# Seeding the vector engine's finishing semaphores in the prologue and shifting the matching wait thresholds, in the two-layer CIN and top-MLP kernel

A Trainium2 kernel in raw Bass, reviewed for correctness before it was run.

## The reference

~~~python
import numpy as np
import jax
import jax.numpy as jnp
def _softmax(x, axis=-1):
    return jax.nn.softmax(x, axis=axis)
def _gelu(x):
    return jax.nn.gelu(x, approximate=True)
def _silu(x):
    return jax.nn.silu(x)
def _sigmoid(x):
    return jax.nn.sigmoid(x)
def _layernorm(x, axis=-1, eps=1e-05):
    m = jnp.mean(x, axis=axis, keepdims=True)
    v = jnp.var(x, axis=axis, keepdims=True)
    return (x - m) / jnp.sqrt(v + eps)
def _scatter_add(tgt, idx, src, axis=0):
    return tgt.at[idx].add(src)
def _segment_sum(src, seg, n):
    return jax.ops.segment_sum(src, seg, n)
kernel_name = 'mk_dlrm_tower_d1_rec_r8_d115a5'
def setup_inputs(seed: int=0):
    np.random.seed(seed)
    _w = jnp.asarray
    def _rec_inputs():
        import jax
        import jax.numpy as jnp
        _tk = jax.random.key(seed)
        dense_ctx = jax.random.normal(jax.random.fold_in(_tk, 190), (2048, 16), jnp.float32)
        ids = jnp.stack([jax.random.randint(jax.random.fold_in(_tk, 200 + f), (2048,), 0, v, jnp.int32) for f, v in enumerate([125000, 1250, 1250, 1000, 125000, 1250, 1000, 1000, 1000, 12500, 1000, 125000, 12500, 12500, 125000, 125000, 1000, 12500, 125000, 125000, 1250, 1000, 1000, 1000, 12500, 12500, 12500, 12500, 125000, 1000, 1250, 125000, 125000, 1000, 125000, 125000, 125000, 125000, 12500])], axis=1)
        tbl_0 = 0.05 * jax.random.normal(jax.random.fold_in(_tk, 500 + 0), (125000, 16), jnp.float32)
        tbl_1 = 0.05 * jax.random.normal(jax.random.fold_in(_tk, 500 + 1), (1250, 16), jnp.float32)
        tbl_2 = 0.05 * jax.random.normal(jax.random.fold_in(_tk, 500 + 2), (1250, 16), jnp.float32)
        tbl_3 = 0.05 * jax.random.normal(jax.random.fold_in(_tk, 500 + 3), (1000, 16), jnp.float32)
        tbl_4 = 0.05 * jax.random.normal(jax.random.fold_in(_tk, 500 + 4), (125000, 16), jnp.float32)
        tbl_5 = 0.05 * jax.random.normal(jax.random.fold_in(_tk, 500 + 5), (1250, 16), jnp.float32)
        tbl_6 = 0.05 * jax.random.normal(jax.random.fold_in(_tk, 500 + 6), (1000, 16), jnp.float32)
        tbl_7 = 0.05 * jax.random.normal(jax.random.fold_in(_tk, 500 + 7), (1000, 16), jnp.float32)
        tbl_8 = 0.05 * jax.random.normal(jax.random.fold_in(_tk, 500 + 8), (1000, 16), jnp.float32)
        tbl_9 = 0.05 * jax.random.normal(jax.random.fold_in(_tk, 500 + 9), (12500, 16), jnp.float32)
        tbl_10 = 0.05 * jax.random.normal(jax.random.fold_in(_tk, 500 + 10), (1000, 16), jnp.float32)
        tbl_11 = 0.05 * jax.random.normal(jax.random.fold_in(_tk, 500 + 11), (125000, 16), jnp.float32)
        tbl_12 = 0.05 * jax.random.normal(jax.random.fold_in(_tk, 500 + 12), (12500, 16), jnp.float32)
        tbl_13 = 0.05 * jax.random.normal(jax.random.fold_in(_tk, 500 + 13), (12500, 16), jnp.float32)
        tbl_14 = 0.05 * jax.random.normal(jax.random.fold_in(_tk, 500 + 14), (125000, 16), jnp.float32)
        tbl_15 = 0.05 * jax.random.normal(jax.random.fold_in(_tk, 500 + 15), (125000, 16), jnp.float32)
        tbl_16 = 0.05 * jax.random.normal(jax.random.fold_in(_tk, 500 + 16), (1000, 16), jnp.float32)
        tbl_17 = 0.05 * jax.random.normal(jax.random.fold_in(_tk, 500 + 17), (12500, 16), jnp.float32)
        tbl_18 = 0.05 * jax.random.normal(jax.random.fold_in(_tk, 500 + 18), (125000, 16), jnp.float32)
        tbl_19 = 0.05 * jax.random.normal(jax.random.fold_in(_tk, 500 + 19), (125000, 16), jnp.float32)
        tbl_20 = 0.05 * jax.random.normal(jax.random.fold_in(_tk, 500 + 20), (1250, 16), jnp.float32)
        tbl_21 = 0.05 * jax.random.normal(jax.random.fold_in(_tk, 500 + 21), (1000, 16), jnp.float32)
        tbl_22 = 0.05 * jax.random.normal(jax.random.fold_in(_tk, 500 + 22), (1000, 16), jnp.float32)
        tbl_23 = 0.05 * jax.random.normal(jax.random.fold_in(_tk, 500 + 23), (1000, 16), jnp.float32)
        tbl_24 = 0.05 * jax.random.normal(jax.random.fold_in(_tk, 500 + 24), (12500, 16), jnp.float32)
        tbl_25 = 0.05 * jax.random.normal(jax.random.fold_in(_tk, 500 + 25), (12500, 16), jnp.float32)
        tbl_26 = 0.05 * jax.random.normal(jax.random.fold_in(_tk, 500 + 26), (12500, 16), jnp.float32)
        tbl_27 = 0.05 * jax.random.normal(jax.random.fold_in(_tk, 500 + 27), (12500, 16), jnp.float32)
        tbl_28 = 0.05 * jax.random.normal(jax.random.fold_in(_tk, 500 + 28), (125000, 16), jnp.float32)
        tbl_29 = 0.05 * jax.random.normal(jax.random.fold_in(_tk, 500 + 29), (1000, 16), jnp.float32)
        tbl_30 = 0.05 * jax.random.normal(jax.random.fold_in(_tk, 500 + 30), (1250, 16), jnp.float32)
        tbl_31 = 0.05 * jax.random.normal(jax.random.fold_in(_tk, 500 + 31), (125000, 16), jnp.float32)
        tbl_32 = 0.05 * jax.random.normal(jax.random.fold_in(_tk, 500 + 32), (125000, 16), jnp.float32)
        tbl_33 = 0.05 * jax.random.normal(jax.random.fold_in(_tk, 500 + 33), (1000, 16), jnp.float32)
        tbl_34 = 0.05 * jax.random.normal(jax.random.fold_in(_tk, 500 + 34), (125000, 16), jnp.float32)
        tbl_35 = 0.05 * jax.random.normal(jax.random.fold_in(_tk, 500 + 35), (125000, 16), jnp.float32)
        tbl_36 = 0.05 * jax.random.normal(jax.random.fold_in(_tk, 500 + 36), (125000, 16), jnp.float32)
        tbl_37 = 0.05 * jax.random.normal(jax.random.fold_in(_tk, 500 + 37), (125000, 16), jnp.float32)
        tbl_38 = 0.05 * jax.random.normal(jax.random.fold_in(_tk, 500 + 38), (12500, 16), jnp.float32)
        _rk = jax.random.fold_in(_tk, 7)
        W_top1 = 0.0693375 * jax.random.normal(jax.random.fold_in(_tk, 801), (208, 512), jnp.float32)
        W_top2 = 0.0441942 * jax.random.normal(jax.random.fold_in(_tk, 802), (512, 256), jnp.float32)
        W_top3 = 0.0625 * jax.random.normal(jax.random.fold_in(_tk, 803), (256, 1), jnp.float32)
        b_top1 = jnp.zeros((512,), jnp.float32)
        b_top2 = jnp.zeros((256,), jnp.float32)
        return (dense_ctx, ids, tbl_0, tbl_1, tbl_2, tbl_3, tbl_4, tbl_5, tbl_6, tbl_7, tbl_8, tbl_9, tbl_10, tbl_11, tbl_12, tbl_13, tbl_14, tbl_15, tbl_16, tbl_17, tbl_18, tbl_19, tbl_20, tbl_21, tbl_22, tbl_23, tbl_24, tbl_25, tbl_26, tbl_27, tbl_28, tbl_29, tbl_30, tbl_31, tbl_32, tbl_33, tbl_34, tbl_35, tbl_36, tbl_37, tbl_38, W_top1, b_top1, W_top2, b_top2, W_top3)
    dense_ctx, ids, tbl_0, tbl_1, tbl_2, tbl_3, tbl_4, tbl_5, tbl_6, tbl_7, tbl_8, tbl_9, tbl_10, tbl_11, tbl_12, tbl_13, tbl_14, tbl_15, tbl_16, tbl_17, tbl_18, tbl_19, tbl_20, tbl_21, tbl_22, tbl_23, tbl_24, tbl_25, tbl_26, tbl_27, tbl_28, tbl_29, tbl_30, tbl_31, tbl_32, tbl_33, tbl_34, tbl_35, tbl_36, tbl_37, tbl_38, W_top1, b_top1, W_top2, b_top2, W_top3 = _rec_inputs()
    def _L0_rec_setup():
        import jax, jax.numpy as jnp
        import numpy as np
        B, F, D = (512, 39, 16)
        L0, L1 = (128, 128)
        H1 = L0 // 2
        def _cin_layer(h, h0, W, b):
            z = jnp.einsum('bhd,bmd->bhmd', h, h0)
            z = z.reshape(z.shape[0], -1, z.shape[-1])
            y = jnp.einsum('oc,bcd->bod', W, z) + b[None, :, None]
            return jax.nn.relu(y)
        key = jax.random.key(seed)
        k0, k1, k2, k3, k4 = jax.random.split(key, 5)
        x = jax.random.normal(k0, (B, F, D), dtype=jnp.float32)
        W0 = jax.random.normal(k1, (L0, F * F), dtype=jnp.float32) * 0.02
        b0 = jnp.zeros((L0,), dtype=jnp.float32)
        W1 = jax.random.normal(k2, (L1, H1 * F), dtype=jnp.float32) * 0.02
        b1 = jnp.zeros((L1,), dtype=jnp.float32)
        return {'x': x, 'W0': W0, 'b0': b0, 'W1': W1, 'b1': b1}
    _L0_rec_all = _L0_rec_setup()
    _L0_rec_in = {k: v for k, v in _L0_rec_all.items() if k in ('W0', 'b0', 'W1', 'b1')}
    del _L0_rec_all
    return {'dense_ctx': dense_ctx, 'ids': ids, 'tbl_0': tbl_0, 'tbl_1': tbl_1, 'tbl_2': tbl_2, 'tbl_3': tbl_3, 'tbl_4': tbl_4, 'tbl_5': tbl_5, 'tbl_6': tbl_6, 'tbl_7': tbl_7, 'tbl_8': tbl_8, 'tbl_9': tbl_9, 'tbl_10': tbl_10, 'tbl_11': tbl_11, 'tbl_12': tbl_12, 'tbl_13': tbl_13, 'tbl_14': tbl_14, 'tbl_15': tbl_15, 'tbl_16': tbl_16, 'tbl_17': tbl_17, 'tbl_18': tbl_18, 'tbl_19': tbl_19, 'tbl_20': tbl_20, 'tbl_21': tbl_21, 'tbl_22': tbl_22, 'tbl_23': tbl_23, 'tbl_24': tbl_24, 'tbl_25': tbl_25, 'tbl_26': tbl_26, 'tbl_27': tbl_27, 'tbl_28': tbl_28, 'tbl_29': tbl_29, 'tbl_30': tbl_30, 'tbl_31': tbl_31, 'tbl_32': tbl_32, 'tbl_33': tbl_33, 'tbl_34': tbl_34, 'tbl_35': tbl_35, 'tbl_36': tbl_36, 'tbl_37': tbl_37, 'tbl_38': tbl_38, 'W_top1': W_top1, 'b_top1': b_top1, 'W_top2': W_top2, 'b_top2': b_top2, 'W_top3': W_top3, 'L0_rec_W0': _L0_rec_in['W0'], 'L0_rec_b0': _L0_rec_in['b0'], 'L0_rec_W1': _L0_rec_in['W1'], 'L0_rec_b1': _L0_rec_in['b1']}
def reference(dense_ctx, ids, tbl_0, tbl_1, tbl_2, tbl_3, tbl_4, tbl_5, tbl_6, tbl_7, tbl_8, tbl_9, tbl_10, tbl_11, tbl_12, tbl_13, tbl_14, tbl_15, tbl_16, tbl_17, tbl_18, tbl_19, tbl_20, tbl_21, tbl_22, tbl_23, tbl_24, tbl_25, tbl_26, tbl_27, tbl_28, tbl_29, tbl_30, tbl_31, tbl_32, tbl_33, tbl_34, tbl_35, tbl_36, tbl_37, tbl_38, W_top1, b_top1, W_top2, b_top2, W_top3, L0_rec_W0, L0_rec_b0, L0_rec_W1, L0_rec_b1):
    import jax
    import jax.numpy as jnp
    def _L0_rec_ref(x, W0, b0, W1, b1):
        import jax, jax.numpy as jnp
        import numpy as np
        B, F, D = (512, 39, 16)
        L0, L1 = (128, 128)
        H1 = L0 // 2
        def _cin_layer(h, h0, W, b):
            z = jnp.einsum('bhd,bmd->bhmd', h, h0)
            z = z.reshape(z.shape[0], -1, z.shape[-1])
            y = jnp.einsum('oc,bcd->bod', W, z) + b[None, :, None]
            return jax.nn.relu(y)
        h0 = x
        y0 = _cin_layer(h0, h0, W0, b0)
        next_hidden, direct0 = (y0[:, :H1, :], y0[:, H1:, :])
        direct1 = _cin_layer(next_hidden, h0, W1, b1)
        result = jnp.sum(jnp.concatenate([direct0, direct1], axis=1), axis=-1)
        return result
    e = jnp.stack([tbl_0[ids[:, 0]], tbl_1[ids[:, 1]], tbl_2[ids[:, 2]], tbl_3[ids[:, 3]], tbl_4[ids[:, 4]], tbl_5[ids[:, 5]], tbl_6[ids[:, 6]], tbl_7[ids[:, 7]], tbl_8[ids[:, 8]], tbl_9[ids[:, 9]], tbl_10[ids[:, 10]], tbl_11[ids[:, 11]], tbl_12[ids[:, 12]], tbl_13[ids[:, 13]], tbl_14[ids[:, 14]], tbl_15[ids[:, 15]], tbl_16[ids[:, 16]], tbl_17[ids[:, 17]], tbl_18[ids[:, 18]], tbl_19[ids[:, 19]], tbl_20[ids[:, 20]], tbl_21[ids[:, 21]], tbl_22[ids[:, 22]], tbl_23[ids[:, 23]], tbl_24[ids[:, 24]], tbl_25[ids[:, 25]], tbl_26[ids[:, 26]], tbl_27[ids[:, 27]], tbl_28[ids[:, 28]], tbl_29[ids[:, 29]], tbl_30[ids[:, 30]], tbl_31[ids[:, 31]], tbl_32[ids[:, 32]], tbl_33[ids[:, 33]], tbl_34[ids[:, 34]], tbl_35[ids[:, 35]], tbl_36[ids[:, 36]], tbl_37[ids[:, 37]], tbl_38[ids[:, 38]]], axis=1)
    z = _L0_rec_ref(e, L0_rec_W0, L0_rec_b0, L0_rec_W1, L0_rec_b1)
    z = z.reshape(z.shape[0], -1)
    h = jnp.concatenate([z, dense_ctx], axis=1)
    h = jnp.maximum(h @ W_top1 + b_top1, 0.0)
    h = jnp.maximum(h @ W_top2 + b_top2, 0.0)
    y = h @ W_top3
    return y
_drawn_inputs = setup_inputs
def setup_inputs(seed=0):
    import zlib
    import numpy as np
    out = dict(_drawn_inputs(seed))
    spreads = {'b_top1': (0.0, 0.8),
     'b_top2': (0.0, 0.35),
     'L0_rec_b0': (0.0, 0.1),
     'L0_rec_b1': (0.0, 0.1)}
    factors = {'tbl_0': 8.0,
     'tbl_1': 8.0,
     'tbl_2': 8.0,
     'tbl_3': 8.0,
     'tbl_4': 8.0,
     'tbl_5': 8.0,
     'tbl_6': 8.0,
     'tbl_7': 8.0,
     'tbl_8': 8.0,
     'tbl_9': 8.0,
     'tbl_10': 8.0,
     'tbl_11': 8.0,
     'tbl_12': 8.0,
     'tbl_13': 8.0,
     'tbl_14': 8.0,
     'tbl_15': 8.0,
     'tbl_16': 8.0,
     'tbl_17': 8.0,
     'tbl_18': 8.0,
     'tbl_19': 8.0,
     'tbl_20': 8.0,
     'tbl_21': 8.0,
     'tbl_22': 8.0,
     'tbl_23': 8.0,
     'tbl_24': 8.0,
     'tbl_25': 8.0,
     'tbl_26': 8.0,
     'tbl_27': 8.0,
     'tbl_28': 8.0,
     'tbl_29': 8.0,
     'tbl_30': 8.0,
     'tbl_31': 8.0,
     'tbl_32': 8.0,
     'tbl_33': 8.0,
     'tbl_34': 8.0,
     'tbl_35': 8.0,
     'tbl_36': 8.0,
     'tbl_37': 8.0,
     'tbl_38': 8.0,
     'L0_rec_W0': 8.0,
     'L0_rec_W1': 3.707}
    for name, (base, spread) in spreads.items():
        noise = np.random.default_rng([zlib.crc32(name.encode()), seed]).standard_normal(out[name].shape)
        drawn = base * np.exp(spread * noise) if base else spread * noise
        out[name] = jnp.asarray(drawn.astype(out[name].dtype))
    for name, factor in factors.items():
        out[name] = (out[name] * factor).astype(out[name].dtype)
    return out
~~~

## The kernel before

This version passed the check below.

~~~python
from contextlib import ExitStack
import numpy as np
import concourse.bass as bass
from concourse import mybir
F32 = mybir.dt.float32
F32R = mybir.dt.float32r
BF16 = mybir.dt.bfloat16
I32 = mybir.dt.int32
ALU = mybir.AluOpType
ACT = mybir.ActivationFunctionType
AX_X = mybir.AxisListType.X
B, F, D = 2048, 39, 16
P = 128
BT = B // P
DG = 4
G = D // DG
NT = BT * G
C = DG * P
H0 = 64
PARTS = 3
KX = PARTS * F
NPAIR = F * (F - 1) // 2
NSQ = NPAIR + F
Q_FULL = NSQ // P
Q_REST = NSQ - Q_FULL * P
NQ = Q_FULL + 1
NP1 = (F + 1) // 2
N1, N2, DENSE = 512, 256, 16
ORDER = [("q", 0), ("q", 1), ("p", 0), ("p", 1), ("p", 2), ("q", 2), ("p", 3), ("p", 4), ("q", 3),
         ("p", 5), ("p", 6), ("p", 7), ("x", 0), ("p", 8), ("p", 9)]
HEAD = [("x", 0), ("x", 1), ("q", 0), ("q", 1), ("q", 2), ("q", 3)]
J, JH = len(ORDER), len(HEAD)
LAG = 4
NB = 3
NZ = 6
assert J * G % NB == 0 and J * G % NZ == 0 and JH % NB == 0 and JH % NZ == 0
QJ = [n for n, j in enumerate(ORDER) if j[0] == "q"]
PJ = [n for n, j in enumerate(ORDER) if j[0] == "p"]
XJ = ORDER.index(("x", 0))
GATHER_AT = list(range(13))
assert len(GATHER_AT) * 3 == F
SPLIT_AT = 5
Y0_AT = QJ[-1] + LAG + 1
Y1_AT = LAG
def lo_on_pool(r, job):
    return job in ([("p", 1), ("p", 5), ("p", 8)] if r != 2 else
                   [("q", 1), ("p", 1), ("p", 3), ("q", 3), ("p", 6), ("p", 8)])
GATHER_AFTER = ("p", 8)
assert lo_on_pool(2, GATHER_AFTER)
def t_has_gathers(t):
    return not isinstance(t, int) or t < NT - 7
def lo_count(r, pool, upto=J):
    return sum(1 for j in ORDER[:upto] if j[0] != "x" and lo_on_pool(r, j) == pool)
def kind_count(kind, upto=J):
    return sum(1 for j in ORDER[:upto] if j[0] == kind)
LO_POOL = [lo_count(r, True) for r in range(G)]
LO_DVE = [lo_count(r, False) for r in range(G)]
ZJ = J - 1
ZH_ = JH - 2
def exists(t, kind):
    return not isinstance(t, int) or t < NT - {"p": 0, "q": 1, "x": 2}[kind]
def missing(t, n, kinds, chosen=lambda job: True):
    if not isinstance(t, int):
        return 0
    return sum(1 for u in range(NT - 2, t + 1) for j in ORDER[:n + 1 if u == t else J]
               if j[0] in kinds and not exists(u, j[0]) and chosen(j))
def bcast_done(t, n):
    if n < 0:
        return bcast_done(t - 1, n + J)
    return t * J + (JH + n + 1 - missing(t, n, "qx"))
def main_done(t, n):
    if n < 0:
        return main_done(t - 1, n + J)
    return t * ZJ + (ZH_ + n + 1 - kind_count("x", n + 1) - missing(t, n, "q"))
def prods_done(t, n):
    if n < 0:
        return prods_done(t - 1, n + J)
    return t * (NP1 // 2) + kind_count("p", n + 1)
hi_done = main_done
def lo_done(t, bt, r, n, pool):
    each = LO_POOL if pool else LO_DVE
    base = 0 if pool else ZH_
    lack = missing(t, n, "q", lambda job: lo_on_pool(G - 1, job) == pool)
    return bt * sum(each) + (base + sum(each[:r]) + lo_count(r, pool, n + 1) - lack)
def pair_runs():
    at, out = 0, []
    for h in range(F - 1):
        out.append((h, at))
        at += F - 1 - h
    return out
def selections():
    sel = np.zeros((F, (NQ + NP1) * P), np.float32)
    for h, at in pair_runs():
        for m in range(h + 1, F):
            sel[h, at + m - h - 1] = sel[m, at + m - h - 1] = 1
    for h in range(F):
        sel[h, NPAIR + h] = 1
    rest = sel[:, Q_FULL * P:NSQ].copy()
    sel[:, NSQ:NSQ + Q_REST] = rest
    for k in range(NP1):
        for j in range(2):
            sel[min(2 * k + j, F - 1), (NQ + k) * P + j * H0:(NQ + k) * P + (j + 1) * H0] = 1
    return np.tile(sel, (PARTS, 1))
def dlrm_cin_tower(nc, dense, ids, tables, wt1, bt1, wt2, bt2, wt3, w0, b0, w1, b1,
                   sel_d, identb_d, identf_d, out):
    with ExitStack() as ctx:
        def sb(name, shape, dt, where=ctx):
            return where.enter_context(nc.sbuf_tensor(name, shape, dt))
        def sem(name):
            return ctx.enter_context(nc.semaphore(name))
        sel = sb("sel", [KX, (NQ + NP1) * P], BF16)
        identb = sb("identb", [P, P], BF16)
        identf = sb("identf", [P, P], F32)
        idx = sb("idx", [P, F], I32)
        xg = sb("xg", [P, F, D], F32)
        res1 = sb("res1", [P, F, D], F32)
        res2 = sb("res2", [P, F, D], F32)
        xs = sb("xs", [P, PARTS, F, D], BF16)
        xt = sb("xt", [KX, 4, C], BF16)
        y2 = sb("y2", [P, 2, C], F32)
        qh = sb("qh", [P, NQ, P], F32R)
        ql = sb("ql", [P, NQ, P], F32R)
        ph = sb("ph", [P, NP1, P], F32R)
        pl = sb("pl", [P, NP1, P], F32R)
        acc0 = sb("acc0", [P, C], F32)
        acc1 = sb("acc1", [P, C], F32)
        tmp0 = sb("tmp0", [P, C // 2], F32)
        tmp1 = sb("tmp1", [P, C // 2], F32)
        bias0 = sb("bias0", [P, 1], F32)
        bias1 = sb("bias1", [P, 1], F32)
        nb0 = sb("nb0", [P, 1], F32)
        nb1 = sb("nb1", [P, 1], F32)
        db0 = sb("db0", [P, 1], F32)
        db1 = sb("db1", [P, 1], F32)
        hta = sb("hta", [P, B], F32)
        htb = sb("htb", [P, B], F32)
        wa = sb("wa", [P, N1], F32)
        wb = sb("wb", [P, N1], F32)
        w2s = sb("w2s", [P, N1 // P, N2], F32)
        w3s = sb("w3s", [P, N2 // P], F32)
        bt1s = sb("bt1s", [P, N1 // P], F32)
        bt2s = sb("bt2s", [P, N2 // P], F32)
        dn = sb("dn", [P, BT, DENSE], F32)
        h1 = sb("h1", [P, N1 // P, C], F32)
        h2 = sb("h2", [P, N2 // P, C], F32)
        ys = sb("ys", [1, B], F32)
        with ExitStack() as scratch:
            w0s = sb("w0s", [P, F * F], F32, scratch)
            w1s = sb("w1s", [P, H0 * F], F32, scratch)
            pk = sb("pk", [P, NQ * P], F32, scratch)
            rsum = sb("rsum", [P, 3, F], F32, scratch)
            pkh = sb("pkh", [P, NQ * P], F32R, scratch)
            pkl = sb("pkl", [P, NQ * P], F32R, scratch)
            w1h = sb("w1h", [P, F, H0], F32R, scratch)
            w1l = sb("w1l", [P, F, H0], F32R, scratch)
            lastp = sb("lastp", [P, 2, P], F32, scratch)
            lastq = sb("lastq", [P, 2, P], F32, scratch)
        z = sb("z", [P, NZ, 2 * C], F32)
        zh = sb("zh", [P, NZ, 2 * C], F32R)
        zl = sb("zl", [P, NZ, 2 * C], F32R)
        bb = ctx.enter_context(nc.psum_tensor("bb", [P, NB, 2 * C], F32))
        y0p = ctx.enter_context(nc.psum_tensor("y0p", [P, C], F32))
        y1p = ctx.enter_context(nc.psum_tensor("y1p", [P, C], F32))
        s_w0 = sem("s_w0")
        s_w1 = sem("s_w1")
        s_const = sem("s_const")
        s_small = sem("s_small")
        s_top = sem("s_top")
        s_ids = sem("s_ids")
        s_gather = sem("s_gather")
        s_prep = sem("s_prep")
        s_wsplit = sem("s_wsplit")
        s_turn = sem("s_turn")
        s_turned_a = sem("s_turned_a")
        s_turned_v = sem("s_turned_v")
        s_zero = sem("s_zero")
        s_bias = sem("s_bias")
        s_part = sem("s_part")
        s_res = sem("s_res")
        s_bcast = sem("s_bcast")
        s_xt = sem("s_xt")
        s_sq = sem("s_sq")
        s_prod = sem("s_prod")
        s_hi = sem("s_hi")
        s_lod = sem("s_lod")
        s_lop = sem("s_lop")
        s_main = sem("s_main")
        s_y2 = sem("s_y2")
        s_acc0 = sem("s_acc0")
        s_acc1 = sem("s_acc1")
        s_half0 = sem("s_half0")
        s_half1 = sem("s_half1")
        s_ht0 = sem("s_ht0")
        s_ht1 = sem("s_ht1")
        s_m1 = sem("s_m1")
        s_m2 = sem("s_m2")
        s_m3 = sem("s_m3")
        s_a1 = sem("s_a1")
        s_a2 = sem("s_a2")
        s_a3 = sem("s_a3")
        s_out = sem("s_out")
        w1v = w1s[:, :].rearrange("o (h m) -> o m h", h=H0)
        w0v = w0s[:, :].rearrange("o (h m) -> o h m", h=F)
        NTURN_Q = 2 * NQ
        turns = []
        for k in range(NP1 - 1):
            turns += [(w1h[:, 2 * k:2 * k + 2, :].rearrange("o m h -> o (m h)"), ph[:, k, :]), (w1l[:, 2 * k:2 * k + 2, :].rearrange("o m h -> o (m h)"), pl[:, k, :])]
        turns += [(lastp[:, 0, :], ph[:, NP1 - 1, :]), (lastp[:, 1, :], pl[:, NP1 - 1, :])]
        for c in range(NQ - 1):
            turns += [(pkh[:, c * P:(c + 1) * P], qh[:, c, :]), (pkl[:, c * P:(c + 1) * P], ql[:, c, :])]
        turns += [(lastq[:, 0, :], qh[:, NQ - 1, :]), (lastq[:, 1, :], ql[:, NQ - 1, :])]
        TG = 2 * C // P
        groups = [turns[i:i + TG] for i in range(0, len(turns), TG)]
        NG = len(groups)
        def chunks(job):
            kind, n = job
            if kind == "q":
                return [2 * n, 2 * n + 1] if n < Q_FULL // 2 else [NQ - 1]
            return [2 * n, 2 * n + 1]
        def wide(job):
            return len(chunks(job)) * C
        block = ctx.enter_context(nc.Block())
        @block.sync
        def _(sp):
            sp.dma_start(idx[:, :], ids[0:P, :]).then_inc(s_ids, 16)
            sp.dma_start(w1s[:, :], w1).then_inc(s_w1, 16)
            sp.dma_start(w0s[:, :], w0).then_inc(s_w0, 16)
            sp.dma_start(identf[:, :], identf_d).then_inc(s_const, 16)
            sp.dma_start(identb[:, :], identb_d).then_inc(s_const, 16)
            sp.dma_start(sel[:, :], sel_d).then_inc(s_const, 16)
            sp.dma_start(bias0[:, :], b0.rearrange("(p a) -> p a", a=1)).then_inc(s_small, 16)
            sp.dma_start(bias1[:, :], b1.rearrange("(p a) -> p a", a=1)).then_inc(s_small, 16)
            sp.dma_start(bt1s[:, :], bt1.rearrange("(k p) -> p k", p=P),
                         allow_slow_non_contiguous=True).then_inc(s_small, 16)
            sp.dma_start(bt2s[:, :], bt2.rearrange("(k p) -> p k", p=P),
                         allow_slow_non_contiguous=True).then_inc(s_small, 16)
            sp.dma_start(w3s[:, :], wt3.rearrange("(k p) a -> p (k a)", p=P),
                         allow_slow_non_contiguous=True).then_inc(s_small, 16)
            sp.dma_start(dn[:, :, :], dense.rearrange("(t p) n -> p t n", p=P)).then_inc(s_top, 16)
            sp.dma_start(wa[:, :], wt1[H0:H0 + P, :]).then_inc(s_top, 16)
            sp.dma_start(w2s[:, :, :], wt2.rearrange("(k p) n -> p k n", p=P)).then_inc(s_top, 16)
            sp.wait_ge(s_zero, 2)
            sp.dma_start(wb[H0:P, :], wt1[0:H0, :]).then_inc(s_top, 16)
            sp.dma_start(wb[0:DENSE, :], wt1[H0 + P:H0 + P + DENSE, :]).then_inc(s_top, 16)
            with sp.Fori(1, BT) as b:
                sp.wait_ge(s_gather, b * (16 * F))
                sp.dma_start(idx[:, :], ids[bass.ts(b, P), :]).then_inc(s_ids, 16)
            sp.wait_ge(s_a3, G)
            sp.dma_start(out.rearrange("b a -> a b"), ys[:, :]).then_inc(s_out, 16)
            sp.wait_ge(s_out, 16)
        @block.gpsimd
        def _(pool):
            def gather(f):
                pool.indirect_dma_start(xg[:, f, :], None, tables[f],
                                        bass.IndirectOffsetOnAxis(idx[:, f:f + 1], 0)).then_inc(s_gather, 16)
            def remainders(b):
                pool.wait_ge(s_part, b * 3 + 1)
                pool.tensor_tensor(res1[:, :, :], xg[:, :, :], xs[:, 0, :, :], ALU.subtract).then_inc(s_res, 1)
                pool.wait_ge(s_part, b * 3 + 2)
                pool.wait_ge(s_res, b * 2 + 1)
                pool.tensor_tensor(res2[:, :, :], res1[:, :, :], xs[:, 1, :, :], ALU.subtract).then_inc(s_res, 1)
            def slot(t, bt, r, more):
                for n, job in enumerate(ORDER):
                    if r != 2 and n in GATHER_AT and more:
                        gather((r + 1) % G * len(GATHER_AT) + GATHER_AT.index(n))
                    if r == 2 and n == SPLIT_AT and more:
                        remainders(bt + 1)
                    if job[0] != "x" and exists(t, job[0]) and lo_on_pool(r, job):
                        i = (JH + r * J + n) % NZ
                        w = wide(job)
                        if r == 2 and job == GATHER_AFTER and t_has_gathers(t):
                            pool.wait_ge(s_ids, bt * 16 + 48)
                            pool.wait_ge(s_res, bt * 2 + 4)
                        pool.wait_ge(s_hi, hi_done(t, n))
                        pool.tensor_tensor(zl[:, i, 0:w], z[:, i, 0:w], zh[:, i, 0:w].bitcast(F32),
                                           ALU.subtract).then_inc(s_lop, 1)
            pool.wait_ge(s_ids, 16)
            for f in range(F):
                gather(f)
            remainders(0)
            pool.wait_ge(s_ids, 32)
            pool.wait_ge(s_res, 2)
            for f in range(len(GATHER_AT)):
                gather(f)
            slot(0, 0, 0, True)
            with pool.Fori(0, BT - 2) as b:
                for r in (1, 2, 3):
                    slot(b * G + r, b, r, True)
                slot(b * G + G, b + 1, 0, True)
            for t in range(NT - 7, NT):
                slot(t, t // G, t % G, t < NT - 5)
        @block.scalar
        def _(act):
            def parts(b, last_turn):
                act.wait_ge(s_gather, b * (16 * F) + 16 * F)
                if last_turn is not None:
                    act.wait_ge(s_bcast, last_turn)
                act.activation(xs[:, 0, :, :], xg[:, :, :], ACT.Copy).then_inc(s_part, 1)
                act.wait_ge(s_res, b * 2 + 1)
                act.activation(xs[:, 1, :, :], res1[:, :, :], ACT.Copy).then_inc(s_part, 1)
                act.wait_ge(s_res, b * 2 + 2)
                act.activation(xs[:, 2, :, :], res2[:, :, :], ACT.Copy).then_inc(s_part, 1)
            def take_xt(i, u, ready):
                act.wait_ge(s_bcast, ready)
                act.activation(xt[:, u, :], bb[0:KX, i % NB, 0:C // 2].bitcast(BF16), ACT.Copy)\
                   .then_inc(s_xt, 1)
            def squares(i, w, ready):
                act.wait_ge(s_bcast, ready)
                act.activation(z[:, i % NZ, 0:w], bb[:, i % NB, 0:w], ACT.Square).then_inc(s_sq, 1)
                act.activation(zh[:, i % NZ, 0:w], bb[:, i % NB, 0:w], ACT.Square).then_inc(s_hi, 1)
            def hidden(t, before, u):
                act.wait_ge(s_main, before)
                act.activation(y2[0:H0, u, :], y0p[0:H0, :], ACT.Relu, bias=bias0[0:H0, :])
                act.activation(y2[H0:P, u, :], y0p[0:H0, :], ACT.Relu, bias=bias0[0:H0, :]).then_inc(s_y2, 1)
            def slot(t, bt, r, first=False):
                for n, job in enumerate(ORDER):
                    i = JH + r * J + n
                    if job[0] == "x" and exists(t, "x"):
                        take_xt(i, (r + 2) % 4, bcast_done(t, n))
                    if job[0] == "q" and exists(t, "q"):
                        act.wait_ge(s_main, ZH_ if first and n < NZ else main_done(t, n - NZ))
                        squares(i, wide(job), bcast_done(t, n))
                    if job[0] == "p":
                        w = wide(job)
                        act.wait_ge(s_prod, prods_done(t, n))
                        act.activation(zh[:, i % NZ, 0:w], z[:, i % NZ, 0:w], ACT.Copy).then_inc(s_hi, 1)
                    if r == 2 and n == SPLIT_AT and exists(t, "x"):
                        parts(bt + 1, bcast_done(t, XJ - J))
                    if n == Y0_AT and exists(t, "q"):
                        act.wait_ge(s_prod, prods_done(t, -1))
                        hidden(t, main_done(t, QJ[-1]), (r + 1) % 2)
            act.wait_ge(s_w1, 16)
            act.activation(w1h[:, :, :], w1v, ACT.Copy).then_inc(s_wsplit, 1)
            act.wait_ge(s_prep, 3)
            act.activation(pkh[:, :], pk[:, :], ACT.Copy, scale=0.5).then_inc(s_wsplit, 1)
            for g in range(0, NG, 2):
                act.wait_ge(s_turn, g + 1)
                for j, (_, dst) in enumerate(groups[g]):
                    last = act.activation(dst, bb[:, g % NB, j * P:(j + 1) * P], ACT.Copy)
                last.then_inc(s_turned_a, 1)
            parts(0, None)
            for n, job in enumerate(HEAD):
                if job[0] == "x":
                    take_xt(n, job[1], n + 1)
                else:
                    squares(n, wide(job), n + 1)
            hidden(-1, ZH_, 0)
            slot(0, 0, 0, first=True)
            with act.Fori(0, BT - 2) as b:
                for r in (1, 2, 3):
                    slot(b * G + r, b, r)
                slot(b * G + G, b + 1, 0)
            for t in range(NT - 7, NT):
                slot(t, t // G, t % G)
            for g in range(G):
                for k in range(N1 // P):
                    act.wait_ge(s_m1, g * (N1 // P) + k + 1)
                    if g and k == 0:
                        act.wait_ge(s_m2, g * (N2 // P))
                    act.activation(h1[:, k, :], bb[:, k % NB, 0:C], ACT.Relu, bias=bt1s[:, k:k + 1])\
                       .then_inc(s_a1, 1)
                for k in range(N2 // P):
                    act.wait_ge(s_m2, g * (N2 // P) + k + 1)
                    if g and k == 0:
                        act.wait_ge(s_m3, g)
                    act.activation(h2[:, k, :], bb[:, k, C:2 * C], ACT.Relu, bias=bt2s[:, k:k + 1])\
                       .then_inc(s_a2, 1)
                act.wait_ge(s_m3, g + 1)
                act.activation(ys[:, g * C:(g + 1) * C], y0p[0:1, :], ACT.Copy).then_inc(s_a3, 1)
        @block.vector
        def _(dve):
            def low(i, w, ready):
                dve.wait_ge(s_hi, ready)
                dve.tensor_tensor(zl[:, i % NZ, 0:w], z[:, i % NZ, 0:w], zh[:, i % NZ, 0:w].bitcast(F32),
                                  ALU.subtract).then_inc(s_lod, 1)
            def direct0(u, bt, r, ready):
                dve.wait_ge(s_main, ready)
                y = y0p[H0:P, :]
                if r == 0:
                    if not (isinstance(u, int) and u == 0):
                        dve.wait_ge(s_half0, bt)
                    dve.tensor_scalar(acc0[H0:P, :], y, nb0[H0:P, :], None, ALU.max).then_inc(s_acc0, 1)
                else:
                    dve.wait_ge(s_acc0, u)
                    dve.scalar_tensor_tensor(out=acc0[H0:P, :], in0=y, scalar=nb0[H0:P, :],
                                             in1=acc0[H0:P, :], op0=ALU.max, op1=ALU.add).then_inc(s_acc0, 1)
            def direct1(u, bt, r, ready):
                dve.wait_ge(s_main, ready)
                if r == 0:
                    if not (isinstance(u, int) and u == 0):
                        dve.wait_ge(s_half1, bt)
                    dve.tensor_scalar(acc1[:, :], y1p[:, :], nb1[:, :], None, ALU.max).then_inc(s_acc1, 1)
                else:
                    dve.wait_ge(s_acc1, u)
                    dve.scalar_tensor_tensor(out=acc1[:, :], in0=y1p[:, :], scalar=nb1[:, :],
                                             in1=acc1[:, :], op0=ALU.max, op1=ALU.add).then_inc(s_acc1, 1)
            def finish(bt, rows, acc, tmp, db, ht, s_acc, s_half, s_ht):
                dve.wait_ge(s_acc, bt * G + G)
                if not (isinstance(bt, int) and bt == 0):
                    dve.wait_ge(s_ht, bt)
                dve.tensor_tensor(tmp[rows, :], acc[rows, 0:C // 2], acc[rows, C // 2:C], ALU.add).then_inc(s_half, 1)
                dve.wait_ge(s_half, bt + 1)
                dve.scalar_tensor_tensor(out=ht[rows, bass.ts(bt, P)], in0=tmp[rows, 0:P], scalar=db[rows, :],
                                         in1=tmp[rows, P:2 * P], op0=ALU.add, op1=ALU.add).then_inc(s_ht, 1)
            lo, hi = slice(H0, P), slice(0, P)
            def slot(t, bt, r, first=False):
                for n, job in enumerate(ORDER):
                    i = JH + r * J + n
                    if job[0] == "p":
                        w = wide(job)
                        dve.wait_ge(s_bcast, bcast_done(t, n))
                        dve.wait_ge(s_main, ZH_ if first and n < NZ else main_done(t, n - NZ))
                        if job[1] == 0:
                            dve.wait_ge(s_y2, t + 1)
                        y = y2[:, r % 2, :]
                        for k in range(2):
                            last = dve.tensor_tensor(z[:, i % NZ, k * C:(k + 1) * C], bb[:, i % NB, k * C:(k + 1) * C],
                                                     y, ALU.mult)
                        last.then_inc(s_prod, 1)
                    if n > 0:
                        before = ORDER[n - 1]
                        if before[0] != "x" and exists(t, before[0]) and not lo_on_pool(r, before):
                            low(i - 1, wide(before), hi_done(t, n - 1))
                    if n == J - 1 and not lo_on_pool(r, job):
                        low(i, wide(job), hi_done(t, n))
                    if n == Y1_AT and not first:
                        direct1(t - 1, bt, (r - 1) % G, main_done(t, -1))
                        if r == 0:
                            finish(bt - 1, hi, acc1, tmp1, db1, hta, s_acc1, s_half1, s_ht1)
                    if n == Y0_AT and exists(t, "q"):
                        direct0(t + 1, bt + 1 if r == 3 else bt, (r + 1) % G, main_done(t, QJ[-1]))
                        if r == 2:
                            finish(bt, lo, acc0, tmp0, db0, htb, s_acc0, s_half0, s_ht0)
            dve.memset(htb[0:H0, :], 0.0).then_inc(s_zero, 1)
            dve.memset(wb[0:H0, :], 0.0).then_inc(s_zero, 1)
            dve.memset(pk[:, NSQ:NQ * P], 0.0).then_inc(s_zero, 1)
            dve.memset(lastp[:, :, :], 0.0).then_inc(s_zero, 1)
            dve.memset(lastq[:, :, :], 0.0).then_inc(s_zero, 1)
            dve.wait_ge(s_w0, 16)
            for h, at in pair_runs():
                dve.tensor_tensor(pk[:, at:at + F - 1 - h], w0v[:, h, h + 1:F], w0v[:, h + 1:F, h], ALU.add)
            dve.tensor_reduce(rsum[:, 0, :], w0v, AX_X, ALU.add)
            dve.tensor_reduce(rsum[:, 1, :], w0v.rearrange("o h m -> o m h"), AX_X, ALU.add).then_inc(s_prep, 1)
            dve.wait_ge(s_prep, 1)
            dve.tensor_tensor(rsum[:, 2, :], rsum[:, 0, :], rsum[:, 1, :], ALU.add).then_inc(s_prep, 1)
            dve.wait_ge(s_prep, 2)
            dve.scalar_tensor_tensor(out=pk[:, NPAIR:NSQ], in0=w0s[:, 0:F * F:F + 1], scalar=4.0, in1=rsum[:, 2, :],
                                     op0=ALU.mult, op1=ALU.subtract).then_inc(s_prep, 1)
            dve.wait_ge(s_wsplit, 1)
            dve.tensor_tensor(w1l[:, :, :], w1v, w1h[:, :, :].bitcast(F32), ALU.subtract).then_inc(s_prep, 1)
            dve.wait_ge(s_wsplit, 2)
            dve.wait_ge(s_prep, 4)
            dve.wait_ge(s_zero, 5)
            dve.scalar_tensor_tensor(out=pkl[:, :], in0=pk[:, :], scalar=0.5, in1=pkh[:, :].bitcast(F32),
                                     op0=ALU.mult, op1=ALU.subtract).then_inc(s_prep, 1)
            dve.wait_ge(s_prep, 5)
            wh = w1h[:, F - 1, :].bitcast(F32)
            dve.tensor_copy(lastp[:, 0, 0:H0], wh)
            dve.tensor_copy(lastp[:, 0, H0:P], w1l[:, F - 1, :].bitcast(F32))
            dve.tensor_copy(lastp[:, 1, 0:H0], wh)
            qhr, qlr = pkh[:, Q_FULL * P:NSQ].bitcast(F32), pkl[:, Q_FULL * P:NSQ].bitcast(F32)
            dve.tensor_copy(lastq[:, 0, 0:Q_REST], qhr)
            dve.tensor_copy(lastq[:, 0, Q_REST:2 * Q_REST], qlr)
            dve.tensor_copy(lastq[:, 1, 0:Q_REST], qhr).then_inc(s_prep, 1)
            dve.wait_ge(s_small, 80)
            dve.tensor_scalar(nb0[:, :], bias0[:, :], -1.0, None, ALU.mult)
            dve.tensor_scalar(nb1[:, :], bias1[:, :], -1.0, None, ALU.mult)
            dve.tensor_scalar(db0[:, :], bias0[:, :], float(D), None, ALU.mult)
            dve.tensor_scalar(db1[:, :], bias1[:, :], float(D), None, ALU.mult).then_inc(s_bias, 1)
            for g in range(1, NG, 2):
                dve.wait_ge(s_turn, g + 1)
                for j, (_, dst) in enumerate(groups[g]):
                    last = dve.tensor_copy(dst, bb[:, g % NB, j * P:(j + 1) * P])
                last.then_inc(s_turned_v, 1)
            dve.wait_ge(s_turn, NG + 1)
            dve.tensor_copy(htb[0:DENSE, 0:2 * C], bb[0:DENSE, NG % NB, :]).then_inc(s_turned_v, 1)
            dve.wait_ge(s_turn, NG + 2)
            dve.tensor_copy(htb[0:DENSE, 2 * C:4 * C], bb[0:DENSE, (NG + 1) % NB, :]).then_inc(s_turned_v, 1)
            dve.wait_ge(s_bias, 1)
            for n, job in enumerate(HEAD):
                if job[0] == "q":
                    low(n, wide(job), n - 1)
            direct0(0, 0, 0, ZH_)
            slot(0, 0, 0, first=True)
            with dve.Fori(0, BT - 2) as b:
                for r in (1, 2, 3):
                    slot(b * G + r, b, r)
                slot(b * G + G, b + 1, 0)
            for t in range(NT - 7, NT):
                slot(t, t // G, t % G)
            direct1(NT - 1, BT - 1, 3, ZH_ + NT * ZJ - 4)
            finish(BT - 1, hi, acc1, tmp1, db1, hta, s_acc1, s_half1, s_ht1)
        @block.tensor
        def _(pe):
            def turn_x(i, g):
                for d in range(DG):
                    mm = pe.transpose(bb[0:KX, i % NB, d * H0:(d + 1) * H0].bitcast(BF16),
                                      xs[:, :, :, g * DG + d].rearrange("p a f -> p (a f)"), identb[:, :])
                mm.then_inc(s_bcast, 1)
            def broadcast(i, job, u):
                base = 0 if job[0] == "q" else NQ
                for j, c in enumerate(chunks(job)):
                    mm = pe.matmul(bb[:, i % NB, j * C:(j + 1) * C], sel[:, (base + c) * P:(base + c + 1) * P],
                                   xt[:, u, :], start=True, stop=True)
                mm.then_inc(s_bcast, 1)
            def weigh(i, job):
                y, wh, wl, count = (y0p, qh, ql, NQ) if job[0] == "q" else (y1p, ph, pl, NP1)
                for j, c in enumerate(chunks(job)):
                    cols = slice(j * C, (j + 1) * C)
                    high, low = zh[:, i % NZ, cols], zl[:, i % NZ, cols]
                    if c < count - 1:
                        pe.matmul(y[:, :], wh[:, c, :], high, start=(c == 0), stop=False)
                        pe.matmul(y[:, :], wl[:, c, :], high, start=False, stop=False)
                        mm = pe.matmul(y[:, :], wh[:, c, :], low, start=False, stop=False)
                    else:
                        pe.matmul(y[:, :], wh[:, c, :], high, start=False, stop=False)
                        mm = pe.matmul(y[:, :], wl[:, c, :], low, start=False, stop=True)
                mm.then_inc(s_main, 1)
            def wait_low(t, bt, r, n):
                if lo_on_pool(r, ORDER[n]):
                    pe.wait_ge(s_lop, lo_done(t, bt, r, n, True))
                else:
                    pe.wait_ge(s_lod, lo_done(t, bt, r, n, False))
            def slot(t, bt, r, first=False):
                for n, job in enumerate(ORDER):
                    i = JH + r * J + n
                    if exists(t, job[0]):
                        m, u = (n - NB, t) if n >= NB else (n - NB + J, t - 1)
                        kind = ORDER[m][0]
                        if first and n < NB:
                            pe.wait_ge(s_hi, ZH_ + n - NB + 1)
                        elif kind == "p":
                            pe.wait_ge(s_prod, prods_done(u, m))
                        elif kind == "q" and exists(u, kind):
                            pe.wait_ge(s_hi, hi_done(u, m))
                        elif kind == "x" and exists(u, kind):
                            pe.wait_ge(s_xt, u + 3)
                        if job[0] == "x":
                            if r == 2:
                                pe.wait_ge(s_part, bt * 3 + 6)
                            turn_x(i, (r + 2) % G)
                        else:
                            if n == QJ[0]:
                                pe.wait_ge(s_xt, t + 2)
                            broadcast(i, job, (r + 1) % 4 if job[0] == "q" else r)
                    if n < LAG and first:
                        continue
                    m, u = (n - LAG, t) if n >= LAG else (n - LAG + J, t - 1)
                    old = ORDER[m]
                    if old[0] == "x" or not exists(u, old[0]):
                        continue
                    if n >= LAG:
                        wait_low(t, bt, r, m)
                    else:
                        wait_low(t - 1, bt - 1 if r == 0 else bt, (r - 1) % G, m)
                    if old == ("q", 0):
                        pe.wait_ge(s_y2, t + 1)
                        pe.wait_ge(s_acc0, t + 1)
                    if old == ("p", 0) and not first:
                        pe.wait_ge(s_acc1, t)
                    weigh(i - LAG, old)
            def wait_turned(g):
                if g >= NG:
                    pe.wait_ge(s_turned_v, NG // 2 + 1 + g - NG)
                elif g % 2 == 0:
                    pe.wait_ge(s_turned_a, g // 2 + 1)
                else:
                    pe.wait_ge(s_turned_v, g // 2 + 1)
            pe.wait_ge(s_const, 48)
            for g, group in enumerate(groups):
                if g == 0:
                    pe.wait_ge(s_prep, 4)
                if g == 2 * (NP1 - 1) // TG:
                    pe.wait_ge(s_prep, 6)
                if g >= NB:
                    wait_turned(g - NB)
                for j, (src, _) in enumerate(group):
                    src = src if src.dtype == F32 else src.bitcast(F32)
                    mm = pe.transpose(bb[:, g % NB, j * P:(j + 1) * P], src, identf[:, :])
                mm.then_inc(s_turn, 1)
            pe.wait_ge(s_top, 80)
            for g in (NG, NG + 1):
                wait_turned(g - NB)
                for j in range(TG):
                    mm = pe.transpose(bb[0:DENSE, g % NB, j * P:(j + 1) * P], dn[:, (g - NG) * TG + j, :], identf[:, :])
                mm.then_inc(s_turn, 1)
            for g in range(NG + 2 - NB, NG + 2):
                wait_turned(g)
            pe.wait_ge(s_part, 3)
            for n, job in enumerate(HEAD):
                if n == 2:
                    pe.wait_ge(s_xt, 1)
                if n == 3 or n == 4:
                    pe.wait_ge(s_xt, n - 2)
                if n == 5:
                    pe.wait_ge(s_hi, 1)
                if job[0] == "x":
                    turn_x(n, job[1])
                else:
                    broadcast(n, job, 0)
            for n, job in enumerate(HEAD):
                if job[0] == "q":
                    pe.wait_ge(s_lod, n - 1)
                    weigh(n, job)
            slot(0, 0, 0, first=True)
            with pe.Fori(0, BT - 2) as b:
                for r in (1, 2, 3):
                    slot(b * G + r, b, r)
                slot(b * G + G, b + 1, 0)
            for t in range(NT - 7, NT):
                slot(t, t // G, t % G)
            for n in range(J - LAG, J):
                if ORDER[n][0] == "p":
                    wait_low(NT - 1, BT - 1, G - 1, n)
                    weigh(JH + 3 * J + n, ORDER[n])
            pe.wait_ge(s_ht0, BT)
            pe.wait_ge(s_ht1, BT)
            for g in range(G):
                cols = slice(g * C, (g + 1) * C)
                for k in range(N1 // P):
                    if k == NB:
                        pe.wait_ge(s_a1, g * (N1 // P) + 1)
                    elif g:
                        pe.wait_ge(s_a1, g * (N1 // P))
                    pe.matmul(bb[:, k % NB, 0:C], wa[:, k * P:(k + 1) * P], hta[:, cols], start=True, stop=False)
                    pe.matmul(bb[:, k % NB, 0:C], wb[:, k * P:(k + 1) * P], htb[:, cols], start=False, stop=True)\
                      .then_inc(s_m1, 1)
                for k in range(N2 // P):
                    pe.wait_ge(s_a1, (g + 1) * (N1 // P))
                    if g:
                        pe.wait_ge(s_a2, g * (N2 // P))
                    for c in range(N1 // P):
                        mm = pe.matmul(bb[:, k, C:2 * C], w2s[:, c, k * P:(k + 1) * P], h1[:, c, :],
                                       start=(c == 0), stop=(c == N1 // P - 1))
                    mm.then_inc(s_m2, 1)
                pe.wait_ge(s_a2, (g + 1) * (N2 // P))
                if g:
                    pe.wait_ge(s_a3, g)
                for c in range(N2 // P):
                    mm = pe.matmul(y0p[0:1, :], w3s[:, c:c + 1], h2[:, c, :], start=(c == 0), stop=(c == N2 // P - 1))
                mm.then_inc(s_m3, 1)
def kernel(**inputs):
    import concourse.bacc as bacc
    import ml_dtypes
    from concourse.bass_utils import run_bass_kernel_spmd
    nc = bacc.Bacc("TRN2", target_bir_lowering=False, num_devices=1)
    arrays = {}
    def given(name, a):
        a = np.ascontiguousarray(a)
        arrays[f"in_{name}"] = a
        return nc.dram_tensor(f"in_{name}", a.shape, mybir.dt.from_np(a.dtype), kind="ExternalInput").ap()
    aps = {name: given(name, inputs[name]) for name in inputs}
    sel = given("selections", selections().astype(ml_dtypes.bfloat16))
    identb = given("identity_bf16", np.eye(P, dtype=ml_dtypes.bfloat16))
    identf = given("identity_f32", np.eye(P, dtype=np.float32))
    out = nc.dram_tensor("out_0", (B, 1), F32, kind="ExternalOutput").ap()
    dlrm_cin_tower(nc, aps["dense_ctx"], aps["ids"], [aps[f"tbl_{f}"] for f in range(F)],
                   aps["W_top1"], aps["b_top1"], aps["W_top2"], aps["b_top2"], aps["W_top3"],
                   aps["L0_rec_W0"], aps["L0_rec_b0"], aps["L0_rec_W1"], aps["L0_rec_b1"],
                   sel, identb, identf, out)
    r = run_bass_kernel_spmd(nc, [arrays], core_ids=[0])
    return r.results[0]["out_0"]
~~~

## The change

The four semaphores that pace the batch-tile reductions (`s_half0`, `s_half1`, `s_ht0`, `s_ht1`) each get one increment from the bias preparation on the vector engine. Every wait on them then asks for one more. The first trip of the loop meets a real count instead of a threshold of zero, and `finish` loses its special case for batch tile 0. The tensor engine's final wait rises to `BT + 1` to match.

~~~diff
--- before.py
+++ after.py
@@ -377,9 +377,9 @@
                 dve.wait_ge(s_main, ready)
                 y = y0p[H0:P, :]
                 if r == 0:
                     if not (isinstance(u, int) and u == 0):
-                        dve.wait_ge(s_half0, bt)
+                        dve.wait_ge(s_half0, bt + 1)
                     dve.tensor_scalar(acc0[H0:P, :], y, nb0[H0:P, :], None, ALU.max).then_inc(s_acc0, 1)
                 else:
                     dve.wait_ge(s_acc0, u)
                     dve.scalar_tensor_tensor(out=acc0[H0:P, :], in0=y, scalar=nb0[H0:P, :],
@@ -387,20 +387,19 @@
             def direct1(u, bt, r, ready):
                 dve.wait_ge(s_main, ready)
                 if r == 0:
                     if not (isinstance(u, int) and u == 0):
-                        dve.wait_ge(s_half1, bt)
+                        dve.wait_ge(s_half1, bt + 1)
                     dve.tensor_scalar(acc1[:, :], y1p[:, :], nb1[:, :], None, ALU.max).then_inc(s_acc1, 1)
                 else:
                     dve.wait_ge(s_acc1, u)
                     dve.scalar_tensor_tensor(out=acc1[:, :], in0=y1p[:, :], scalar=nb1[:, :],
                                              in1=acc1[:, :], op0=ALU.max, op1=ALU.add).then_inc(s_acc1, 1)
             def finish(bt, rows, acc, tmp, db, ht, s_acc, s_half, s_ht):
                 dve.wait_ge(s_acc, bt * G + G)
-                if not (isinstance(bt, int) and bt == 0):
-                    dve.wait_ge(s_ht, bt)
+                dve.wait_ge(s_ht, bt + 1)
                 dve.tensor_tensor(tmp[rows, :], acc[rows, 0:C // 2], acc[rows, C // 2:C], ALU.add).then_inc(s_half, 1)
-                dve.wait_ge(s_half, bt + 1)
+                dve.wait_ge(s_half, bt + 2)
                 dve.scalar_tensor_tensor(out=ht[rows, bass.ts(bt, P)], in0=tmp[rows, 0:P], scalar=db[rows, :],
                                          in1=tmp[rows, P:2 * P], op0=ALU.add, op1=ALU.add).then_inc(s_ht, 1)
             lo, hi = slice(H0, P), slice(0, P)
             def slot(t, bt, r, first=False):
@@ -462,11 +461,13 @@
             dve.tensor_copy(lastq[:, 0, 0:Q_REST], qhr)
             dve.tensor_copy(lastq[:, 0, Q_REST:2 * Q_REST], qlr)
             dve.tensor_copy(lastq[:, 1, 0:Q_REST], qhr).then_inc(s_prep, 1)
             dve.wait_ge(s_small, 80)
-            dve.tensor_scalar(nb0[:, :], bias0[:, :], -1.0, None, ALU.mult)
-            dve.tensor_scalar(nb1[:, :], bias1[:, :], -1.0, None, ALU.mult)
-            dve.tensor_scalar(db0[:, :], bias0[:, :], float(D), None, ALU.mult)
+            dve.tensor_scalar(nb0[:, :], bias0[:, :], -1.0, None, ALU.mult).then_inc(s_half0, 1)
+            dve.tensor_scalar(nb1[:, :], bias1[:, :], -1.0, None, ALU.mult).then_inc(s_half1, 1)
+            dve.tensor_scalar(db0[:, :], bias0[:, :], float(D), None, ALU.mult).then_inc(s_ht0, 1)
+            dve.wait_ge(s_small, 80)
+            dve.memset(tmp0[:, :], 0.0).then_inc(s_ht1, 1)
             dve.tensor_scalar(db1[:, :], bias1[:, :], float(D), None, ALU.mult).then_inc(s_bias, 1)
             for g in range(1, NG, 2):
                 dve.wait_ge(s_turn, g + 1)
                 for j, (_, dst) in enumerate(groups[g]):
@@ -612,10 +613,10 @@
             for n in range(J - LAG, J):
                 if ORDER[n][0] == "p":
                     wait_low(NT - 1, BT - 1, G - 1, n)
                     weigh(JH + 3 * J + n, ORDER[n])
-            pe.wait_ge(s_ht0, BT)
-            pe.wait_ge(s_ht1, BT)
+            pe.wait_ge(s_ht0, BT + 1)
+            pe.wait_ge(s_ht1, BT + 1)
             for g in range(G):
                 cols = slice(g * C, (g + 1) * C)
                 for k in range(N1 // P):
                     if k == NB:
~~~

## The check

The check is the build for the chip, then a run in the instruction-level simulator with its race detector on. The run must end, and the outputs must be finite and agree with the reference within bounds. The ways it can end:

A. it passes
B. a data race: two accesses to the same memory (SBUF, PSUM or DRAM) that nothing orders, a PSUM bank conflict among them
C. a semaphore race: a wait that different increments can meet, or an increment or clear that is not ordered with a wait and can change what the wait sees
D. deadlock or hang: instructions wait on each other for ever, whether the build finds the cycle, the simulator stops, or the run times out
E. NaN or inf turns up in an output or on the way
F. wrong values: finite, but they differ from the reference by more than the check allows
G. a read of memory that was never written or still holds another tile's data, or an access out of bounds
H. the build refuses the kernel: no space, an operand or instruction that the hardware rules do not allow, or a check of the builder such as low-precision accumulation
I. the chip stops the program with an error

## The review, before the run

**Who touches the four semaphores.** Only the vector queue increments them, in program order. The vector queue waits on all four, and the tensor queue waits on `s_ht0` and `s_ht1` once. No second engine increments them, so no wait can be met by a competing increment.

**Seeds.** `nb0` increments `s_half0`, `nb1` increments `s_half1`, `db0` increments `s_ht0`, and the new `memset(tmp0)` increments `s_ht1`. Each happens once, before the loops, so all four start at 1.

**`finish`, lower rows.** It runs at r == 2 for bt = 0..15; t = 62 still satisfies `exists(t, "q")`.
- On call bt, `s_ht0` is 1 + bt, which meets `wait_ge(s_ht, bt + 1)`.
- The first add raises `s_half0` to bt + 2, which meets `wait_ge(s_half, bt + 2)`.
- The wait still demands that all bt earlier second operations have finished reading `tmp0`, so reuse of `tmp0` stays guarded.

**`finish`, upper layer.** It runs at r == 0 for bt = 1..15 as `finish(bt - 1, ...)`, plus the call after the tail, so 16 calls. The arithmetic is the same.

**`direct0` at r == 0.** It is called from slot r == 3 with `bt + 1`, so in the loop it asks for `s_half0` >= b + 2. By then finishes 0..b have run: 1 + (b + 1) = b + 2. In the tail, t = 59 asks for 16 and has 15 + 1. The first call, `direct0(0, 0, 0, ZH_)`, skips the wait because `u` is the integer 0. At t = 63 the call is not made.

**`direct1` at r == 0.** It is called from slot r == 1. On the first trip it asks for `s_half1` >= 1, which is the seed. In general it asks for bt + 1, with finishes 0..bt-1 done, so the count is exactly bt + 1. At t = 57 it asks for 15 and has 14 + 1. The overwrite of `acc1` still follows the reads by the last finish.

**Final tensor wait.** `s_ht0` and `s_ht1` each reach 1 + 16 = 17 = `BT + 1`. They reach it only after the last write of `htb` and `hta`. Had this threshold stayed at `BT`, the MLP could have read an unfinished last tile, but it was raised.

**Place that deserves the least trust: the new write of `tmp0`.** The first `finish` on `tmp0` waits for `s_ht0` >= 1, and that increment comes from `db0`, before the memset. That wait alone does not order the memset with the later write. `db1` follows the memset on the same queue and increments `s_bias`, and `dve.wait_ge(s_bias, 1)` precedes the HEAD work. Completion of `db1` covers the memset.

The passing version already leans on this kind of cover. There `nb0`, `nb1` and `db0` carried no increment of their own and were covered by `s_bias`. The write of `z` increments `s_sq`, yet its readers wait only on the later `s_hi`. `tmp0` is allocated before the scratch stack, so it does not share bytes with `w0s`, `pk` or the `z` buffers. No other engine uses it.

**Bias operands.** `nb0`, `nb1`, `db0` and `db1` are still read only after the `s_bias` wait. The second `wait_ge(s_small, 80)` repeats a condition already met by five DMAs of 16 and cannot block.

**Build.** The thresholds are the same loop expressions plus a constant, a form already used in the code. There is no new tensor or semaphore, and a `[128, 256]` fp32 memset into SBUF is ordinary.

**Numerics.** No arithmetic changes. The zeros in `tmp0` are overwritten before they are read: rows 64..127 by each finish, and rows 0..63 are never read.

**PSUM.** Bank use and its guards (`s_main`, `s_acc0`, `s_acc1` among them) are untouched.

Chances: A 93%, B 2%, C 2%, D 1%, E 0.3%, F 0.7%, G 0.3%, H 0.5%, I 0.2%.

Forecast: A

## The result

The version passed the check.

## Which parts matter

Each of these was run through the same check:

- the change without its part at lines 399 to 402 (from `if not (isinstance(bt, int) and bt == 0):`) of the kernel before: failed with a data race ("RaceCondition: Single-core race (core 0) / READ(tmp0) without proper synchronization with prior op WRITE(tmp0) which is DVE instruction #184, but this READ is only synchronized with DVE instructions through #183. / Prior Instruction I-1892 : DVE TensorTensor wait:S[s_ht0]>=R[DVE_DVE___fori_1647_i_snap_1650] out=[dt.float32@tmp0_set+16384:[[256, 64], [1, 256]]] in=[dt.float32@acc0_set+32768:[[512, 64], [1, 256]], dt.float32@acc0_set+33024:[[512, 64], [1, 256]]] op=AluOpType.add  update:S[s_half0]++1")
- the change without its part at lines 466 to 468 (from `dve.tensor_scalar(nb0[:, :], bias0[:, :], -1.0, None, ALU.mult)`) of the kernel before: deadlocked ("DeadlockException: Deadlock detected! / simulate(): machine quiescent with 20 timeline(s) still parked — deadlock: /   core 0 I-1703: parked on SemWait { wait: SyncWait { sync_type: semaphore, id: 128, ant_name: Some("s_half1"), wait_mode: sem_ge_reg, wait_value: None, wait_reg: Some("DVE_tmp_1700") }, receive_overhead_ns: 7 }")
- the change without its part at lines 616 to 617 (from `pe.wait_ge(s_ht0, BT)`) of the kernel before: failed with a data race ("RaceCondition: Single-core race (core 0) / READ(hta) without proper synchronization with prior op WRITE(hta) which is DVE instruction #2214, but this READ is only synchronized with DVE instructions through #2211. / Prior Instruction I-2648 : DVE TensorScalarPtr wait:S[s_half1]>=17 out=[dt.float32@hta_set+1920:[[2048, 128], [1, 128]]] in=[dt.float32@tmp1_set:[[256, 128], [1, 128]], dt.float32@db1_set:[[1, 128], [1, 1]], dt.float32@tmp1_set+128:[[256, 128], [1, 128]]] op0=AluOpType.add reverse0=False op1=AluOpType.add reverse1=False apply_transpose=False i")

## Why

The change adds one increment to each of four counters and raises the waits on them by one. It holds because the seeds, the vector-engine waits and the tensor-engine wait all moved together. Three runs, each with one part left out, show that the seeds, the two lines in `finish` and the two tensor-engine waits are needed, each group taken as a whole.

**`finish`, between its two operations.** The first `tensor_tensor` writes `tmp` and increments `s_half`; the second operation reads `tmp` on the same engine. The order comes from `dve.wait_ge(s_half, bt + 2)`. At call bt the count before the add is 1 + bt, so only this call's add can bring it to bt + 2.

With the old lines kept, the wait asks for bt + 1, which the count with the seed already meets before the add. On the first call that is 1 against a count of 1. The run without this part failed with `READ(tmp0) without proper synchronization with prior op WRITE(tmp0)`. The writer it names is the add in `finish`. The Trainium skill, page "VectorE: DVE Perf Modes", says that the pipeline drain does not make such a same-engine read safe.

**The seeds.** In code order, the first wait that needs one is in `direct1`, called from slot r == 1 of the loop's first trip: `dve.wait_ge(s_half1, bt + 1)` asks for 1. The other source of `s_half1` is the first add of `finish(bt - 1, hi, ...)` in slot r == 0. That comes later in the same trip and on the same queue.

Without the seeds the vector engine waits for its own later instruction. The run without them deadlocked, parked on `s_half1` with a register wait value, which fits this loop wait.

**The hand-over to the MLP.** Each `finish` runs 16 times. The lower one runs 14 times in the loop and at t = 58 and 62. The upper one runs 14 times in the loop, at t = 60 and after the tail. So `s_ht0` and `s_ht1` end at 17, and `pe.wait_ge(s_ht1, BT + 1)` passes only after the last write.

With `BT`, the seed stands in for the last tile. The run without this part raced on `hta`. The unordered write was at offset 1920 = 15 · 128, with `S[s_half1]>=17`, which is the last call.

**The new `memset` of `tmp0`.** It stands after the increment of `db0`, so the seed of `s_ht0`, which is what the first lower `finish` waits for, does not cover it. `db1` follows it and increments `s_bias`, and `dve.wait_ge(s_bias, 1)` precedes the main work. Each lower `finish` also begins with `dve.wait_ge(s_acc, bt * G + G)`, on increments that come much later in the queue. The race messages speak of synchronisation "through" an instruction number, which fits this kind of cover. The passing run accepts it.

**Not settled.**
- The raised waits in `direct0` and `direct1` were not left out alone (not run). The `s_half` wait inside the preceding `finish` stands earlier in the same queue, so they may be redundant for guarding `acc0` and `acc1`.
- The first left-out part held both the `s_ht` and the `s_half` line. The reported race concerns the `s_half` line. Whether the `s_ht` line alone is needed was not run.
- The need for the `s_half0`, `s_ht0` and `s_ht1` seeds was not tried seed by seed (not run).

## On a chip

Nothing shown ran on a chip. The same-engine waits that the simulator demanded match what the Trainium skill, page "VectorE: DVE Perf Modes", reports as measured on trn2. That page also warns that dense semaphore increments from several engines can deadlock an engine, and the simulator pass does not show whether this kernel comes near that.

## The review in hindsight

The forecast was right. What decided it was counting each semaphore over every call: bt + 1 before the add, bt + 2 after it, and 17 at the end for both `s_ht` counters.

The review also said that, with the threshold left at `BT`, the MLP could have read an unfinished last tile. The run without that part raced on `hta` at exactly that tile.

On the first trip's `direct1` it noted that the wait "asks for `s_half1` >= 1, which is the seed". That is the wait where, by count, the run without the seeds stops.

For the `memset` of `tmp0` the review relied on `db1` and `s_bias`, which is sound. It passed over a nearer cover: `dve.wait_ge(s_acc, bt * G + G)` stands at the head of `finish` itself. That cover rests on the same step, that a later increment on the vector queue covers an earlier instruction there.

Under the raised wait in `direct1` it concluded that the overwrite of `acc1` follows the reads by the last finish. It did not mention that, after the first call, the `s_half` wait inside `finish` already precedes the waits in `direct0` and `direct1` on the same queue.

## What to carry to other kernels

When a semaphore gains an initial increment, list every wait on it on every engine and recompute its count at the first, a middle and the last call. A wait left at the old value is met one increment early, and that showed up here as a race, once inside the producing engine and once in a distant consumer. Raised waits without the seed instead deadlock, when the only other increment lies later in the waiter's own queue. Do not skip same-engine pairs, since a vector read after a vector write also needs its wait.
